# A change to a kernel

A Trainium2 kernel in raw Bass. Each change is traced through the code before it is run; then its result is given, and at the end why.

## The inputs

From the reference program:

~~~python
kernel_name = 'mk_adaln_attn_ffn_d1_seqx_r4_9a31cd'
~~~

The reference program's inputs, by name, type and shape:

~~~text
x: float32 [4, 512, 256]
cond_256: float32 [4, 64]
L0_cond_q_right: float32 [4, 64]
L0_cond_spectral_gate: float32 [1, 1, 1, 64]
L0_attn_Wq: float32 [256, 256]
L0_attn_bq: float32 [256]
L0_attn_Wk: float32 [256, 256]
L0_attn_bk: float32 [256]
L0_attn_Wv: float32 [256, 256]
L0_attn_bv: float32 [256]
L0_cond2_Wq: float32 [256, 256]
L0_cond2_Wk: float32 [256, 256]
L0_cond2_Wv: float32 [256, 256]
L0_cond2_Wo: float32 [256, 256]
L0_cond2_g1w: float32 [256, 64]
L0_cond2_g1b: float32 [256]
L0_cond2_b1w: float32 [256, 64]
L0_cond2_b1b: float32 [256]
L0_cond2_g2w: float32 [256, 64]
L0_cond2_g2b: float32 [256]
L0_cond2_b2w: float32 [256, 64]
L0_cond2_b2b: float32 [256]
L0_cond2_gate_w: float32 [1024, 256]
L0_cond2_hid_w: float32 [1024, 256]
L0_cond2_out_w: float32 [256, 1024]
L0_ffn_weight_int8: int8 [256, 256]
L0_ffn_weight_scale: float32 [256, 1]
L0_ffn_bias: float32 [256]
~~~

## The kernel

This version passes the check below. Parts that the changes do not touch are left out, as marked.

~~~python
from contextlib import ExitStack
import numpy as np
import concourse.bass as bass
from concourse import mybir
ALU = mybir.AluOpType
ACT = mybir.ActivationFunctionType
AX = mybir.AxisListType
F32 = mybir.dt.float32
F32R = mybir.dt.float32r
BF16 = mybir.dt.bfloat16
I32 = mybir.dt.int32
I8 = mybir.dt.int8
P = 128
B, T, D = 4, 512, 256
C = D // P
NT = T // P
HEADS, DH = 16, 16
HG = 4
GROUPS = HEADS // HG
HID = 1024
NF = HID // P
QD = 64
DT = 64
EPS_Q, EPS_N, EPS_S = 1e-8, 1e-6, 1e-5
MASKED = -3e38
ROUND = 1.5 * 2.0 ** 23
RSQRT_SEED = 0x5F3759DF
PARTS = 3
ROWS = DH * 6
SHIFT = 2
M_ORDER = []
for _u in range(HEADS * NT):
    M_ORDER.append(("max", _u))
    if _u % (HG * NT) == 1 and _u > HG * NT:
        M_ORDER.append(("turn", _u // (HG * NT) - 1))
M_ORDER.append(("turn", GROUPS - 1))
NM = len(M_ORDER)
M_TURN = [M_ORDER.index(("turn", g)) for g in range(GROUPS)]
STEPS = GROUPS * NT * 2
Q_AFTER_F = 2
M_BEHIND = {4: (1, 1, 1, 1, 1, 1), 5: (1, 1, 2, 1, 1, 2), 6: (1, 1, 2, 1, 1, 2), 7: (1, 1, 1, 1, 1, 1, 1, 1, 1, 1)}
PRODUCT_AT = 4
M_AHEAD = sum(sum(v) for v in M_BEHIND.values())
DOWN_LAG = 2
WARM = (14, 2, 12, 13, 4, 5, 8, 10, 12, 12, 28)
OUT_ORDER = (3, 0, 1, 2)
OUT_TILES = [(b, m, m == 1 and b != OUT_ORDER[-1]) for b in OUT_ORDER for m in range(C)]
SPREAD_AT = 1
TURN_O = 12
STK = 16 * 6
M_AHEAD_FIRST = 24
M_PER_STEP = [2, 1] * 4 + [2] * 11 + [1] * 13
M_PER_STEP_FIRST = [3] * 8 + [2] * 24
def m_bank(p, first):
    return 4 + p % (4 if first and p < M_AHEAD_FIRST else 2)
def m_schedule(first):
    at, plan = M_AHEAD_FIRST if first else M_AHEAD, []
    for t in range(STEPS):
        n = (M_PER_STEP_FIRST if first else M_PER_STEP)[t]
        plan.append(list(range(at, min(at + n, NM))))
        at = min(at + n, NM)
    return plan
def rotation_tables():
    sl = np.array([[1, -1, -1, -1], [1, 1, -1, 1], [1, 1, 1, -1], [1, -1, 1, 1]], np.float32)
    sr = np.array([[1, -1, -1, -1], [1, 1, 1, -1], [1, -1, 1, 1], [1, 1, -1, 1]], np.float32)
    conj = np.array([1, -1, -1, -1], np.float32)
    sr = sr * np.array([[conj[k ^ j] for j in range(4)] for k in range(4)], np.float32)
    return sl, sr
def build(nc, xT, rot, cst, wa, ba, bv, wq2, wo, wg, wu, wd, gbw, gbb, condT, w8, ws8, onesr, out):
    with ExitStack() as ctx:
        def sb(name, shape, dt=F32, c=ctx):
            return c.enter_context(nc.sbuf_tensor(name, shape, dt))
        def sem(name):
            return ctx.enter_context(nc.semaphore(name))
        pairs = [ctx.enter_context(nc.psum_tensor(f"banks{2 * i}{2 * i + 1}", [P, 2, 512], F32)) for i in range(4)]
        bank = [pairs[i // 2][:, i % 2, :] for i in range(8)]
        w1h, w1l = sb("w1h", [P, C, 3 * D], F32R), sb("w1l", [P, C, 3 * D], F32R)
        mih, mil = sb("mih", [P, C, D], F32R), sb("mil", [P, C, D], F32R)
        w2h, w2l = sb("w2h", [P, C, 3 * D], F32R), sb("w2l", [P, C, 3 * D], F32R)
        woh, wol = sb("woh", [P, C, D], F32R), sb("wol", [P, C, D], F32R)
        wgh, wgl = sb("wgh", [P, C, HID], F32R), sb("wgl", [P, C, HID], F32R)
        wuh, wul = sb("wuh", [P, C, HID], F32R), sb("wul", [P, C, HID], F32R)
        wdh, wdl = sb("wdh", [P, NF, D], F32R), sb("wdl", [P, NF, D], F32R)
        w8b = sb("w8b", [P, C, D], BF16)
        ident = sb("ident", [P, P])
        mask = sb("mask", [P, P])
        onesc = sb("onesc", [P, 2])
        bv16 = sb("bv16", [P, D])
        bqk = sb("bqk", [P, 4])
        gball = sb("gball", [P, B, 8])
# ... lines 91 to 95 left out
        xh, xl = sb("xh", [P, C, T], F32R), sb("xl", [P, C, T], F32R)
        x1b, x3b = sb("x1b", [P, C, T]), sb("x3b", [P, C, T])
        vx = sb("vx", [P, NT, HEADS, 2 * DH])
        onat, oraw = sb("onat", [P, NT, D]), sb("oraw", [P, 2, T])
# ... lines 100 to 106 left out
        def scope(*tensors):
            with ExitStack() as c:
                got = [sb(*t, c=c) for t in tensors]
            return got
# ... lines 111 to 113 left out
        SL = T + 384 + 256 + 128
# ... lines 115 to 123 left out
        ctx.enter_context(nc.sbuf_tensor("region1", [P, 36 * 256], F32))
# ... lines 125 to 128 left out
        ctx.enter_context(nc.sbuf_tensor("region2", [P, 32 * 256], F32))
# ... lines 130 to 132 left out
        ctx.enter_context(nc.sbuf_tensor("region3", [P, 12 * 256], F32))
        x1d = nc.dram_tensor("x1d", [B, P, C, T], F32).ap()
        x3d = nc.dram_tensor("x3d", [B, P, C, T], F32).ap()
        qpd = nc.dram_tensor("qpd", [C, 2, PARTS, P, T], BF16).ap()
        rowd = nc.dram_tensor("rowd", [GROUPS, SHIFT, HG * T], BF16).ap()
# ... lines 138 to 141 left out
        x_in, xh_ok, xl_ok = sem("x_in"), sem("xh_ok"), sem("xl_ok")
        x1_out, x3_out, y_out, re_in = sem("x1_out"), sem("x3_out"), sem("y_out"), [sem(f"re_in{i}") for i in range(3)]
        qkv1_ps, qk1h_ok, qk1l_ok, vt_ok, v1h_ok, v1l_ok = (sem(n) for n in ("qkv1_ps", "qk1h_ok", "qk1l_ok", "vt_ok", "v1h_ok", "v1l_ok"))
        lg_ps, masked_ok, nm1_ok, p1_ok, rz1_ok, ph_ok, pl_ok = (sem(n) for n in ("lg_ps", "masked_ok", "nm1_ok", "p1_ok", "rz1_ok", "ph_ok", "pl_ok"))
# ... lines 146 to 152 left out
        of_ps, oh_ok, ol_ok, wo_ps, x2_ok = (sem(n) for n in ("of_ps", "oh_ok", "ol_ok", "wo_ps", "x2_ok"))
        g_ps, u_ps, sg_ok, hf_ok, swh_ok, swl_ok, d_ps, x3_ok, am_ok = (sem(n) for n in ("g_ps", "u_ps", "sg_ok", "hf_ok", "swh_ok", "swl_ok", "d_ps", "x3_ok", "am_ok"))
        gmax_ok, xs_ok, ra_ok, rb_ok, q8_ok, y_ps, yt_ok, y_ok = (sem(n) for n in ("gmax_ok", "xs_ok", "ra_ok", "rb_ok", "q8_ok", "y_ps", "yt_ok", "y_ok"))
        x1c_ok, y_pool = sem("x1c_ok"), sem("y_pool")
        block = ctx.enter_context(nc.Block())
        def x1_of(b):
            return x1b[:, :, :] if b == B - 1 else xr1[:, b, :, :]
        def x3_of(b):
            return x3b[:, :, :] if b == B - 1 else xr3[:, b, :, :]
        def jcols(j):
            at = sum(T - P * i for i in range(j))
            return at, at + T - P * j
        @block.sync
        def _(sp):
# ... lines 167 to 176 left out
            sp.dma_start(st2[:, :, :], wq2.rearrange("(k p) o -> p k o", p=P)).then_inc(ld_w2, 16)
            sp.dma_start(sto[:, :, :], wo.rearrange("(k p) o -> p k o", p=P)).then_inc(ld_wo, 16)
            sp.dma_start(w8i[:, :, :], w8.rearrange("(k p) o -> p k o", p=P)).then_inc(ld_w8, 16)
            def row(n, g):
                sp.wait_ge(m_ok, n * NM + M_TURN[g] + 1)
                sp.dma_start(rowd[g].rearrange("s (r l) -> r s l", l=P), nb[:, g % 2, :, :]).then_inc(row_out, 16)
                sp.wait_ge(row_out, n * 16 * GROUPS + 16 * (g + 1))
                sp.dma_start(qs[ROWS:ROWS + SHIFT, HG * g:HG * (g + 1), :],
                             rowd[g].rearrange("s (h l) -> s h l", l=T)).then_inc(row_in[g % 2], 16)
            def body(old, new):
                if new is not None:
                    sp.wait_ge(x1_ok, new * 2 + 2)
                    sp.dma_start(x1d[new], x1b[:, :, :]).then_inc(x1_out, 16)
                    for ct in range(C):
                        for op in range(2):
                            sp.wait_ge(qc_ok, new * 4 + 2 * ct + op + 1)
                            sp.dma_start(qpd[ct, op].rearrange("s p t -> p s t"), qp[:, 2 * ct + op, :, :]).then_inc(qp_out[op], 16)
                        for g in (2 * ct, 2 * ct + 1):
                            sp.dma_start(ks[ROWS:ROWS + SHIFT, HG * g:HG * (g + 1), :], onesr).then_inc(stk[g], 16)
                        def stack_rows(op, g):
                            parts = qpd[ct, op].rearrange("s (d h) t -> s d h t", d=DH)[:, :, HG * (g % 2):HG * (g % 2 + 1), :]
                            stack, heads = (qs, ks)[op], slice(HG * g, HG * (g + 1))
                            if op == 0:
                                twice = parts[0:2].rearrange("s d h t -> (s d) h t").unsqueeze(0).broadcast_to([2, 2 * DH, HG, T])
                                sp.dma_start(stack[0:4 * DH, heads, :], twice).then_inc(stk[g], 16)
                            else:
                                for i in range(2):
                                    twice = parts[1 + i:2 + i].broadcast_to([2, DH, HG, T])
                                    sp.dma_start(stack[2 * DH * i:2 * DH * (i + 1), heads, :], twice).then_inc(stk[g], 16)
                            sp.dma_start(stack[4 * DH:ROWS, heads, :], parts[0:3:2]).then_inc(stk[g], 16)
                        sp.wait_ge(qp_out[0], new * 32 + 16 * ct + 16)
                        stack_rows(0, 2 * ct)
                        sp.wait_ge(qp_out[1], new * 32 + 16 * ct + 16)
                        stack_rows(1, 2 * ct)
                        stack_rows(0, 2 * ct + 1)
                        stack_rows(1, 2 * ct + 1)
                    row(new, 0)
                if old is not None and new is not None:
                    sp.wait_ge(x3_ok, old * 2 + 2)
                    sp.dma_start(x3d[old], x3b[:, :, :]).then_inc(x3_out, 16)
                if new is not None:
                    row(new, 1)
                    sp.wait_ge(nrm[0]["hh_ok"], new * 2 + 2)
                    sp.wait_ge(nrm[0]["hl_ok"], new * 2 + 2)
                    nxt = new + 1
                    sp.dma_start(xf[:, :, :], xT[nxt].rearrange("(k p) t -> p k t", p=P)).then_inc(x_in, 16)
                    row(new, 2)
                    row(new, 3)
            body(None, 0)
            with sp.Fori(0, B - 1) as i:
                body(i, i + 1)
            sp.wait_ge(pv_ps, B * STEPS)
            for b in range(B - 1):
                sp.dma_start(xr3[:, b, :, :], x3d[b]).then_inc(re_in[b], 16)
                sp.dma_start(xr1[:, b, :, :], x1d[b]).then_inc(re_in[b], 16)
            for i, (b, m, by_pool) in enumerate(OUT_TILES):
                count = sum(1 for tile in OUT_TILES[:i + 1] if tile[2] == by_pool)
                sp.wait_ge(y_pool if by_pool else y_ok, count)
                sp.dma_start(out[b, P * m:P * (m + 1), :], x1_of(b)[:, m, :]).then_inc(y_out, 16)
            sp.wait_ge(y_out, 16 * B * C)
            sp.wait_ge(x1_out, 16 * B)
            sp.wait_ge(x3_out, 16 * (B - 1))
            sp.wait_ge(x_in, 16 * (B + 1))
        @block.tensor
        def _(pe):
            def mm(o, l, r, start, stop):
                return nc.tensor.matmul(o, l, r, start=start, stop=stop)
            def mm3(o, lh, ll, rh, rl, start, stop):
                mm(o, lh, rh, start, False)
                mm(o, lh, rl, False, False)
                return mm(o, ll, rh, False, stop)
            def norm_sum(k, n, bk):
                s = nrm[k]
                pe.wait_ge(s["sqs_ok"], n + 1)
                for tt in range(NT):
                    last = mm(bank[bk][:, tt:tt + 1], sqr[:, 0, P * tt:P * (tt + 1)], onesc[:, 0:1], True, True)
                last.then_inc(s["sum_ps"], 1)
            def norm_spread(k, n, bk):
                s = nrm[k]
                pe.wait_ge(s["chain"], n * CH + CH)
                for tt in range(NT):
                    last = mm(bank[bk][:, P * tt:P * (tt + 1)], nr[:, tt:tt + 1].broadcast_to([P, P]), ident[:, :], True, True)
                last.then_inc(s["bc_ps"], 1)
            def max_entry(n, p, first):
                bk = bank[m_bank(p, first)]
                before = [i for i in range(p) if m_bank(i, first) == m_bank(p, first)]
                if before:
                    pe.wait_ge(m_ok, n * NM + before[-1] + 1)
                else:
                    pe.wait_ge(vx_ok, n * 2 + p % 2 + 1)
                kind, u = M_ORDER[p]
                if kind == "max":
                    g, c, lt = u // (HG * NT), u % (HG * NT) // NT, u % NT
                    h = HG * g + c
                    if u % (HG * NT) == 0:
                        pe.wait_ge(stk[g], n * STK + STK)
                    mm(bk[:, :], qs[0:ROWS, h, P * lt:P * (lt + 1)], ks[0:ROWS, h, :], True, True).then_inc(m_ps, 1)
                else:
                    pe.wait_ge(m_ok, n * NM + M_ORDER.index(("max", (u + 1) * HG * NT - 1)) + 1)
                    nc.tensor.transpose(bk[0:HG * NT, 0:P], nmx[:, u % 2, :], ident[:, :]).then_inc(m_ps, 1)
            def pv(n, q, between=lambda: None):
                g, mt, pair = q // 8, q % 8 // 2, q % 2
                if q % 8 == 0 and g >= 2:
                    pe.wait_ge(on_ok, n * GROUPS + g - 1)
                for j in range(2):
                    if j == 1:
                        between()
                    c = 2 * pair + j
                    last = mm(bank[6 + g % 2][32 * c:32 * c + 32, :], vx[:, mt, HG * g + c, :], p2[:, q // 2 % 4, c, :],
                              mt == 0, mt == NT - 1)
                last.then_inc(pv_ps, 1)
            def turn_o(n, g):
                pe.wait_ge(oraw_ok, n * GROUPS + g + 1)
                for lt in range(NT):
                    last = nc.tensor.transpose(bank[6 + g % 2][:, P * lt:P * (lt + 1)], oraw[:, g % 2, P * lt:P * (lt + 1)], ident[:, :])
                last.then_inc(ot_ps, 1)
            def keep_warm(n, bk):
                for _ in range(n):
                    mm(bank[bk][:, :], idle[:, 0:P], idle[:, :], True, True)
# ... lines 296 to 305 left out
            def body(old, new):
# ... lines 307 to 365 left out
                if new is not None:
# ... lines 367 to 373 left out
                    for jt in range(NT):
# ... lines 375 to 379 left out
                        for m in range(C):
                            last = mm3(bank[4 + m][:, P * jt:T], v1h[:, jt, P * m:P * (m + 1)], v1l[:, jt, P * m:P * (m + 1)],
                                       ph[:, a:b], pl[:, a:b], False, jt == NT - 1)
                            if jt == NT - 1:
                                last.then_inc(x1_ps, 1)
                else:
                    norm_spread(1, old, 6)
                    keep_warm(WARM[9], 4)
                def down(f, slot, half=range(C)):
                    pe.wait_ge(swh_ok, old * NF + f + 1)
                    pe.wait_ge(swl_ok, old * NF + f + 1)
                    for m in half:
                        last = mm3(bank[6 + m][:, :], wdh[:, f, P * m:P * (m + 1)], wdl[:, f, P * m:P * (m + 1)],
                                   swh[:, f % 3, :], swl[:, f % 3, :], f == 0, f == NF - 1)
                        if m == C - 1:
                            last.then_inc(d_ps, 1)
                        m_behind(min(f + DOWN_LAG, NF - 1), slot + m)
                if old is not None:
                    if new is None or not isinstance(old, int):
                        pe.wait_ge(su_pool, SU_POOL)
                ahead = iter(range(M_AHEAD))
                def m_behind(f, slot):
                    if new is not None and old is not None and f in M_BEHIND and slot < len(M_BEHIND[f]):
                        for _ in range(M_BEHIND[f][slot]):
                            max_entry(new, next(ahead), False)
                def qk2(u):
                    op, ct = u % 2, u // 2
                    if u >= 2:
                        pe.wait_ge(r_ok, new * 4 + u - 1)
                    c0 = D * op + P * ct
                    for kt in range(C):
                        if u == 0:
                            pe.wait_ge(nrm[0]["hh_ok"], new * 2 + kt + 1)
                            pe.wait_ge(nrm[0]["hl_ok"], new * 2 + kt + 1)
                        last = mm3(bank[4 + u % 2][:, :], w2h[:, kt, c0:c0 + P], w2l[:, kt, c0:c0 + P],
                                   h1h[:, kt, :], h1l[:, kt, :], kt == 0, kt == C - 1)
                    last.then_inc(qkv2_ps, 1)
                for f in range(NF):
                    for j, (wh, wl, s) in enumerate(((wgh, wgl, g_ps), (wuh, wul, u_ps))):
                        if old is not None and f >= 2:
                            pe.wait_ge(sg_ok if j == 0 else hf_ok, old * NF + f - 1)
                        for kt in range(C):
                            if old is not None:
# ... lines 423 to 450 left out
                    if old is not None and f >= DOWN_LAG:
                        down(f - DOWN_LAG, 4, range(1) if between else range(C))
                    if between:
                        qk2(2)
# ... lines 455 to 458 left out
                            pe.wait_ge(r_ok, new * 4 + 3 + vv)
                            for j in range(2):
                                tt = 2 * vv + j
                                for kt in range(C):
                                    last = mm3(bank[4 + vv][:, D * j:D * (j + 1)], h1h[:, kt, P * tt:P * (tt + 1)], h1l[:, kt, P * tt:P * (tt + 1)],
                                               w2h[:, kt, 2 * D:3 * D], w2l[:, kt, 2 * D:3 * D], kt == 0, kt == C - 1)
                            last.then_inc(qkv2_ps, 1)
                if old is not None:
                    down(NF - 2, 6)
                    down(NF - 1, 8)
                if new is None:
                    return
                if old is None:
                    for p in range(M_AHEAD_FIRST):
                        max_entry(new, p, True)
                if old is not None:
                    pe.wait_ge(hf_ok, old * NF + NF)
                plan = m_schedule(old is None)
                for t in range(STEPS):
                    g, mt, pair = t // 8, t % 8 // 2, t % 2
                    if t % 8 == 0:
                        pe.wait_ge(row_in[g % 2], new * 32 + 16 * (g // 2 + 1))
                    if t >= 2:
                        pe.wait_ge(exp_ok, new * STEPS + t - 1)
                    entries = iter(plan[t])
                    def one_max():
                        p = next(entries, None)
                        if p is not None:
                            max_entry(new, p, old is None)
                    for j in range(2):
                        h = HG * g + 2 * pair + j
                        last = mm(bank[2 * (t % 2) + j][:, :], ks[:, h, P * mt:P * (mt + 1)], qs[:, h, :], True, True)
                        if j == 0 and t % 2 == 1:
                            one_max()
                    last.then_inc(st_ps, 1)
                    if t % 2 == 0:
                        one_max()
                    if t == 2 and old is not None:
                        pe.wait_ge(x3_ok, old * 2 + 2)
                    if t >= 2:
                        pv(new, t - 2, one_max if t % 2 == 0 else lambda: None)
                    for _ in plan[t]:
                        one_max()
                    if t >= TURN_O and (t - TURN_O) % 8 == 0:
                        turn_o(new, (t - TURN_O) // 8)
                pe.wait_ge(exp_ok, new * STEPS + STEPS - 1)
                pv(new, STEPS - 2)
            body(None, 0)
            with pe.Fori(0, B - 1) as i:
                body(i, i + 1)
            body(B - 1, None)
            keep_warm(WARM[10], 4)
            for i, b in enumerate(OUT_ORDER):
                pe.wait_ge(q8_ok, i + 1)
                for m in range(C):
                    for kt in range(C):
                        last = mm(bank[2 * i + m][:, :], w8b[:, kt, P * m:P * (m + 1)], q8[:, b, kt, :], kt == 0, kt == C - 1)
                    last.then_inc(y_ps, 1)
        @block.scalar
        def _(act):
            def copy(o, i):
                return nc.scalar.activation(o, i, ACT.Copy)
            act.wait_ge(x_in, 16)
            copy(xh[:, :, :], xf[:, :, :]).then_inc(xh_ok, 1)
            act.wait_ge(su_dve, SU_MI)
            copy(mih[:, :, :], mi_[:, :, :]).then_inc(su_act, 1)
            for i, (c0, c1, ct) in enumerate(W1_PIECES):
                act.wait_ge(su_pe, 1 + i)
                copy(w1h[:, ct, c0:c1], bank[4 + i][:, 0:c1 - c0]).then_inc(su_act, 1)
            act.wait_ge(ld_w2, 16)
            copy(w2h[:, :, :], st2[:, :, :]).then_inc(su_act, 1)
            act.wait_ge(ld_wo, 16)
            copy(woh[:, :, :], sto[:, :, :]).then_inc(su_act, 1)
            def body(old, new):
                if old is not None:
                    act.wait_ge(pv_ps, old * STEPS + STEPS)
# ... lines 535 to 547 left out
                if old is not None:
                    for m in range(C):
                        act.wait_ge(x2_ok, old * 2 + m + 1)
                        nc.scalar.activation(sqr[:, m, :], x3b[:, m, :], ACT.Square).then_inc(nrm[1]["sq_ok"], 1)
                if new is not None:
                    def scaled(jt):
                        a, b = jcols(jt)
                        act.wait_ge(rz1_ok, new * NT + jt + 1)
                        nc.scalar.activation(ph[:, a:b], pf[:, a:b], ACT.Copy, scale=rz1[:, jt:jt + 1]).then_inc(ph_ok, 1)
# ... lines 557 to 566 left out
                def norm_high(k, n, gb, high):
                    for ct in range(C):
                        act.wait_ge(nrm[k]["hf_ok"], n * 2 + ct + 1)
                        nc.scalar.activation(high[:, ct, :], xf[:, ct, :], ACT.Identity, bias=gb[:, 2 + ct:3 + ct]).then_inc(nrm[k]["hh_ok"], 1)
# ... lines 571 to 576 left out
                def silu(f):
                    act.wait_ge(g_ps, old * NF + f + 1)
                    if f >= 2:
                        act.wait_ge(hf_ok, old * NF + f - 1)
                    nc.scalar.activation(sg[:, f % 2, :], bank[2 * (f % 2)][:, :], ACT.Silu).then_inc(sg_ok, 1)
                def high(f):
                    act.wait_ge(hf_ok, old * NF + f + 1)
                    if f >= 3:
                        act.wait_ge(d_ps, old * NF + f - 2)
                    copy(swh[:, f % 3, :], hf[:, f % 2, :]).then_inc(swh_ok, 1)
                for f in range(NF):
                    if f == Q_AFTER_F and new is not None:
                        norm_high(0, new, gb1, h1h)
                    if old is not None:
                        silu(f)
                        if f >= 1:
                            high(f - 1)
                    if new is None:
                        b, m = (f // C + B - 1) % B, f % C
                        if b != B - 1:
                            act.wait_ge(re_in[b], 32)
                        x1 = x1_of(b)[:, m, :]
                        nc.scalar.activation(x1, x1, ACT.Identity, bias=sc8[:, 2 + m:3 + m]).then_inc(x1c_ok, 1)
                    if f == Q_AFTER_F and new is not None:
                        def second(u):
                            act.wait_ge(r_ok, new * 4 + u + 1)
                            copy(qp[:, u, 1, :], sqr[:, u % 2, :]).then_inc(qb_ok, 1)
                        for u in range(4):
                            act.wait_ge(qkv2_ps, new * 6 + u + 1)
                            copy(qp[:, u, 2 * (u % 2), :], bank[4 + u % 2][:, :]).then_inc(qa_ok, 1)
                            second(u)
                        for vv in range(2):
                            act.wait_ge(qkv2_ps, new * 6 + 5 + vv)
                            copy(vx[:, 2 * vv:2 * vv + 2, :, 0:DH],
                                 bank[4 + vv][:, :].rearrange("p (t h d) -> p t h d", t=2, d=DH)).then_inc(vx_ok, 1)
                if old is not None:
                    high(NF - 1)
                if new is None:
                    return
                for t in range(STEPS):
                    act.wait_ge(st_ps, new * STEPS + t + 1)
                    if t >= 8:
                        act.wait_ge(pv_ps, new * STEPS + t - 7)
                    pair = t % 2
                    nc.scalar.activation(p2[:, t // 2 % 4, 2 * pair:2 * pair + 2, :], pairs[pair][:, :, :], ACT.Exp, scale=0.25).then_inc(exp_ok, 1)
                    if t >= 10 and (t - 10) % 8 == 0:
                        g = (t - 10) // 8
                        act.wait_ge(pv_ps, new * STEPS + 8 * g + 8)
                        copy(oraw[:, g % 2, :], bank[6 + g % 2][:, :]).then_inc(oraw_ok, 1)
                    if t == 20:
                        act.wait_ge(x_in, new * 16 + 32)
                        copy(xh[:, :, :], xf[:, :, :]).then_inc(xh_ok, 1)
            body(None, 0)
            with act.Fori(0, B - 1) as i:
                body(i, i + 1)
            body(B - 1, None)
            act.wait_ge(xs_ok, 3)
            n = 0
            for i, (b, m, by_pool) in enumerate(OUT_TILES):
                if by_pool:
                    act.wait_ge(y_ps, i + 1)
                    if n >= 2:
                        act.wait_ge(y_pool, n - 1)
                    nc.scalar.activation(yt[:, n % 2, :], bank[i][:, :], ACT.Copy, scale=rzos[0][:, m:m + 1]).then_inc(yt_ok, 1)
                    n += 1
        @block.vector
        def _(dve):
            def tt(o, a, b, op):
                return nc.vector.tensor_tensor(o, a, b, op)
            def rsqrt(x, y, s, base):
                w = x.shape[1]
                nc.vector.tensor_scalar(y.bitcast(I32), x.bitcast(I32), -0.5, float(RSQRT_SEED), ALU.mult, ALU.add).then_inc(s, 1)
                at = base + 1
                for _ in range(3):
                    dve.wait_ge(s, at)
                    tt(nsq[:, 0:w], y, y, ALU.mult).then_inc(s, 1)
                    dve.wait_ge(s, at + 1)
                    nc.vector.scalar_tensor_tensor(nt_[:, 0:w], nsq[:, 0:w], -0.5, x, ALU.mult, ALU.mult).then_inc(s, 1)
                    dve.wait_ge(s, at + 2)
                    nc.vector.scalar_tensor_tensor(y, nt_[:, 0:w], 1.5, y, ALU.add, ALU.mult).then_inc(s, 1)
                    at = at + 3
                return at
            def norm_rsqrt(k, n, bk):
                s = nrm[k]
                dve.wait_ge(s["sum_ps"], n + 1)
                nc.vector.tensor_scalar(nxs, bank[bk][:, 0:NT], 1.0 / D, EPS_N, ALU.mult, ALU.add).then_inc(s["chain"], 1)
                dve.wait_ge(s["chain"], n * CH + 1)
                rsqrt(nxs, nr, s["chain"], n * CH + 1)
            def norm_apply(k, n, bk, src, gb):
                s = nrm[k]
                if k == 0:
                    dve.wait_ge(x1_ok, n * 2 + 2)
                dve.wait_ge(s["gb_ok"], n + 1)
                dve.wait_ge(s["bc_ps"], n + 1)
                for ct in range(C):
                    nc.vector.scalar_tensor_tensor(xf[:, ct, :], src[:, ct, :], gb[:, ct:ct + 1], bank[bk][:, :],
                                                   ALU.mult, ALU.mult).then_inc(s["hf_ok"], 1)
            def norm_low(k, n, gb, high, low):
                s = nrm[k]
                for ct in range(C):
                    dve.wait_ge(s["hh_ok"], n * 2 + ct + 1)
                    nc.vector.scalar_tensor_tensor(low[:, ct, :], xf[:, ct, :], gb[:, 2 + ct:3 + ct], high[:, ct, :].bitcast(F32),
                                                   ALU.add, ALU.subtract).then_inc(s["hl_ok"], 1)
            def normalise(n, g):
                dve.wait_ge(ot_ps, n * GROUPS + g + 1)
                rzo = rzos[g % 2]
                o = bank[6 + g % 2][:, :].rearrange("p (t c e) -> p t c e", t=NT, c=HG)
                nc.vector.reciprocal(rzo.rearrange("p (t c e) -> p t c e", t=NT, e=1), o[:, :, :, DH:DH + 1]).then_inc(rzo_ok, 1)
                dve.wait_ge(rzo_ok, n * GROUPS + g + 1)
                tt(onat[:, :, HG * DH * g:HG * DH * (g + 1)].rearrange("p t (c e) -> p t c e", c=HG), o[:, :, :, 0:DH],
                   rzo.rearrange("p (t c e) -> p t c e", t=NT, e=1).broadcast_to([P, NT, HG, DH]), ALU.mult).then_inc(on_ok, 1)
            def max_entry(n, p, first):
                dve.wait_ge(m_ps, n * NM + p + 1)
                bk = bank[m_bank(p, first)]
                kind, u = M_ORDER[p]
                if kind == "max":
                    i = u % (HG * NT)
                    nc.vector.tensor_reduce(nmx[:, u // (HG * NT) % 2, i:i + 1], bk[:, :], AX.X, ALU.max, negate=True).then_inc(m_ok, 1)
                else:
                    if u >= 2:
                        dve.wait_ge(row_out, n * 16 * GROUPS + 16 * (u - 1))
                    nc.vector.tensor_copy(nb[:, u % 2, 0, :], bk[0:HG * NT, 0:P]).then_inc(nb_ok, 1)
                    dve.wait_ge(nb_ok, n * GROUPS + u + 1)
                    tt(nb[:, u % 2, 1, :], bk[0:HG * NT, 0:P], nb[:, u % 2, 0, :], ALU.subtract).then_inc(m_ok, 1)
            nc.vector.memset(idle[:, :], 0.0).then_inc(idle_ok, 1)
            k = [0]
            def done(ins):
                ins.then_inc(su_dve, 1)
                k[0] += 1
                return k[0]
            def step(ins):
                dve.wait_ge(su_dve, done(ins))
# ... lines 709 to 714 left out
            dve.wait_ge(su_dve, square)
            sums = done(nc.vector.tensor_reduce(norms, quats.rearrange("p (a k) -> p a k", k=4), AX.X, ALU.add))
            dve.wait_ge(su_dve, lr)
            signed = done(tt(L, L, sign, ALU.mult))
            dve.wait_ge(su_dve, sums)
            floor = done(nc.vector.tensor_scalar(norms, norms, EPS_Q, None, ALU.add))
            dve.wait_ge(su_dve, signed)
            done(nc.vector.tensor_reduce(coef, L.rearrange("p (a k) -> p a k", k=4), AX.X, ALU.add))
            dve.wait_ge(su_dve, floor)
            step(tt(norms[:, 0:1], norms[:, 0:1], norms[:, 1:2], ALU.mult))
# ... lines 725 to 729 left out
            assert k[0] == SU_MT
            step(tt(coef[:, 0:8], coef[:, 0:8], diag, ALU.add))
            step(tt(mi_[:, :, :].rearrange("p k (j d) -> p (k j) d", d=QD), delta.unsqueeze(1).broadcast_to([P, 8, QD]),
                    coef[:, 0:8].unsqueeze(2).broadcast_to([P, 8, QD]), ALU.mult))
# ... lines 734 to 751 left out
            def body(old, new):
                def low1(u):
                    dve.wait_ge(qk1h_ok, new * 4 + u + 1)
                    nc.vector.scalar_tensor_tensor(q1l[:, u, :], bank[u][:, :], bqk[:, u:u + 1], q1h[:, u, :].bitcast(F32),
                                                   ALU.add, ALU.subtract).then_inc(qk1l_ok, 1)
                if new is not None:
                    if old is not None:
# ... lines 759 to 771 left out
                if new is not None:
                    for vv in range(2):
                        dve.wait_ge(qkv1_ps, new * 6 + 5 + vv)
                        nc.vector.scalar_tensor_tensor(vt[:, 2 * vv:2 * vv + 2, :], bank[4 + vv][:, :].rearrange("p (t d) -> p t d", d=D), 1.0 / 16,
                                                       bv16[:, :].unsqueeze(1).broadcast_to([P, 2, D]), ALU.mult, ALU.add).then_inc(vt_ok, 1)
                if old is not None:
                    for m in range(C):
                        dve.wait_ge(wo_ps, old * 2 + m + 1)
                        tt(x3b[:, m, :], bank[6 + m][:, :], x1b[:, m, :], ALU.add).then_inc(x2_ok, 1)
                def column_max(jt):
                    dve.wait_ge(lg_ps, new * NT + jt + 1)
                    tt(bank[jt][:, 0:P], bank[jt][:, 0:P], mask[:, :], ALU.add).then_inc(masked_ok, 1)
                    dve.wait_ge(masked_ok, new * NT + jt + 1)
                    nc.vector.tensor_reduce(nm1[:, jt:jt + 1], bank[jt][:, 0:T - P * jt], AX.X, ALU.max, negate=True).then_inc(nm1_ok, 1)
                def column_sum(jt):
                    dve.wait_ge(p1_ok, new * NT + jt + 1)
                    nc.vector.reciprocal(rz1[:, jt:jt + 1], z1[:, jt:jt + 1]).then_inc(rz1_ok, 1)
                def low_p(jt):
                    a, b = jcols(jt)
                    dve.wait_ge(ph_ok, new * NT + jt + 1)
                    nc.vector.scalar_tensor_tensor(pl[:, a:b], pf[:, a:b], rz1[:, jt:jt + 1], ph[:, a:b].bitcast(F32),
                                                   ALU.mult, ALU.subtract).then_inc(pl_ok, 1)
                if new is not None:
                    column_max(0)
                if old is not None:
                    dve.wait_ge(nrm[1]["sq_ok"], old * 2 + 2)
                    tt(sqr[:, 0, :], sqr[:, 0, :], sqr[:, 1, :], ALU.add).then_inc(nrm[1]["sqs_ok"], 1)
                if new is not None:
                    column_max(1)
                    column_max(2)
                    column_sum(0)
                    column_max(3)
                    column_sum(1)
                    low_p(0)
                if old is not None:
                    norm_rsqrt(1, old, 6)
                if new is not None:
                    column_sum(2)
                    low_p(1)
                    column_sum(3)
                if new is None:
                    dve.wait_ge(xl_ok, B + 1)
                if old is not None:
                    norm_apply(1, old, 6, x3b, gb2)
                if new is not None:
                    low_p(2)
                    low_p(3)
                if old is not None:
                    norm_low(1, old, gb2, h2h, h2l)
                def product(f):
                    dve.wait_ge(sg_ok, old * NF + f + 1)
                    dve.wait_ge(u_ps, old * NF + f + 1)
                    if f >= 2:
                        dve.wait_ge(swh_ok, old * NF + f - 1)
                        dve.wait_ge(swl_ok, old * NF + f - 1)
                    tt(hf[:, f % 2, :], bank[2 * (f % 2) + 1][:, :], sg[:, f % 2, :], ALU.mult).then_inc(hf_ok, 1)
                if new is not None:
                    dve.wait_ge(nrm[0]["sq_ok"], new * 2 + 1)
                    nc.vector.tensor_copy(x1b[:, 0, :], bank[4][:, :]).then_inc(x1_ok, 1)
                    dve.wait_ge(nrm[0]["sq_ok"], new * 2 + 2)
                    tt(sqr[:, 0, :], sqr[:, 0, :], sqr[:, 1, :], ALU.add).then_inc(nrm[0]["sqs_ok"], 1)
                    nc.vector.tensor_copy(x1b[:, 1, :], bank[5][:, :]).then_inc(x1_ok, 1)
                if old is None:
                    dve.wait_ge(su_pe, 1 + len(W1_PIECES))
                    dve.wait_ge(ld_gb, 16 * 3)
                    tt(gball[:, :, :], bank[7][:, 0:32].rearrange("p (i b) -> p b i", b=B), gbbt[:, :].unsqueeze(1).broadcast_to([P, B, 8]), ALU.add).then_inc(su_dve, 1)
                    dve.wait_ge(su_dve, SU_ALL + 1)
                    nc.vector.tensor_copy(gb1[:, :], gball[:, 0, 0:4]).then_inc(nrm[0]["gb_ok"], 1)
                ahead = iter(range(M_AHEAD))
                def m_behind(f, a, b):
                    if new is not None and old is not None and f in M_BEHIND:
                        for _ in range(sum(M_BEHIND[f][a:b])):
                            max_entry(new, next(ahead), False)
                for f in range(NF):
                    m_behind(f, 0, PRODUCT_AT)
                    if old is not None:
                        product(f)
                    if f == 0 and new is not None:
                        norm_rsqrt(0, new, 4)
                    if f == 1 and new is not None:
                        norm_apply(0, new, 4, x1b, gb1)
                        norm_low(0, new, gb1, h1h, h1l)
                    if f == Q_AFTER_F and new is not None:
                        def third(u):
                            dve.wait_ge(qb_ok, new * 4 + u + 1)
                            dve.wait_ge(r_ok, new * 4 + u + 1)
                            tt(qp[:, u, 2 - 2 * (u % 2), :], sqr[:, u % 2, :], qp[:, u, 1, :], ALU.subtract).then_inc(qc_ok, 1)
                        for u in range(4):
                            dve.wait_ge(qa_ok, new * 4 + u + 1)
                            if u >= 2:
                                dve.wait_ge(qb_ok, new * 4 + u - 1)
                                dve.wait_ge(qc_ok, new * 4 + u - 1)
                            tt(sqr[:, u % 2, :], bank[4 + u % 2][:, :], qp[:, u, 2 * (u % 2), :], ALU.subtract).then_inc(r_ok, 1)
                            if u == 1:
                                third(0)
                                third(1)
                        third(2)
                        third(3)
                    m_behind(f, PRODUCT_AT, None)
                if old is None:
                    for p in range(M_AHEAD_FIRST):
                        max_entry(new, p, True)
                if old is not None:
                    dve.wait_ge(d_ps, old * NF + NF)
                    for m in range(C):
                        tt(x3b[:, m, :], bank[6 + m][:, :], x3b[:, m, :], ALU.add).then_inc(x3_ok, 1)
                def largest():
                    dve.wait_ge(x3_ok, old * 2 + 2)
                    nc.vector.tensor_reduce(acur, x3b[:, :, :], AX.XY, ALU.max, apply_absolute_value=True).then_inc(am_ok, 1)
                    dve.wait_ge(am_ok, old * 2 + 1)
                    tt(amax, amax, acur, ALU.max).then_inc(am_ok, 1)
                if new is None:
                    largest()
                    return
                plan = m_schedule(old is None)
                for t in range(STEPS):
                    for p in plan[t]:
                        max_entry(new, p, old is None)
                    if t > TURN_O and (t - TURN_O) % 8 == 1:
                        normalise(new, (t - TURN_O) // 8)
                    if t == STEPS - 8 and old is not None:
                        largest()
                dve.wait_ge(x1_out, new * 16 + 16)
                if old is not None:
                    dve.wait_ge(x3_out, old * 16 + 16)
            body(None, 0)
            with dve.Fori(0, B - 1) as i:
                body(i, i + 1)
            body(B - 1, None)
            dve.wait_ge(gmax_ok, 1)
            nc.vector.tensor_scalar(xsc, gmax, 1.0 / 127, EPS_S, ALU.mult, ALU.max).then_inc(xs_ok, 1)
            dve.wait_ge(xs_ok, 1)
            nc.vector.reciprocal(xinv, xsc).then_inc(xs_ok, 1)
            nc.vector.tensor_scalar(rzos[0][:, 0:2], sc8[:, 0:2], xsc, None, ALU.mult).then_inc(xs_ok, 1)
            dve.wait_ge(xs_ok, 3)
            def scale_and_round(k):
                b = OUT_ORDER[k]
                x = x3_of(b)
                if b != B - 1:
                    dve.wait_ge(re_in[b], 32)
                nc.vector.tensor_scalar(x, x, xinv, ROUND, ALU.mult, ALU.add).then_inc(ra_ok, 1)
            def whole(k):
                dve.wait_ge(ra_ok, k + 1)
                b = OUT_ORDER[k]
                nc.vector.tensor_scalar(q8[:, b, :, :], x3_of(b), ROUND, 127.0, ALU.subtract, ALU.min).then_inc(rb_ok, 1)
            def clamp(k):
                dve.wait_ge(rb_ok, k + 1)
                b = OUT_ORDER[k]
                nc.vector.tensor_scalar(q8[:, b, :, :], q8[:, b, :, :], -128.0, None, ALU.max).then_inc(q8_ok, 1)
            def finish(i):
                b, m, _ = OUT_TILES[i]
                x1 = x1_of(b)[:, m, :]
                dve.wait_ge(x1c_ok, B * C)
                dve.wait_ge(y_ps, i + 1)
                nc.vector.scalar_tensor_tensor(x1, bank[i][:, :], rzos[0][:, m:m + 1], x1, ALU.mult, ALU.add).then_inc(y_ok, 1)
            def finish_batch(k):
                for i in range(C * k, C * (k + 1)):
                    if not OUT_TILES[i][2]:
                        finish(i)
# ... lines 931 to 940 left out
        def _(pool):
            def low(o, a, b):
                return nc.gpsimd.tensor_tensor(o, a, b, ALU.subtract)
            stage = [x3b[:, 0, :], x3b[:, 1, :]]
            chunks = []
            for w, wh, wl in ((wg, wgh, wgl), (wu, wuh, wul)):
                for kt in range(C):
                    for c in range(HID // 512):
                        chunks.append((w[P * kt:P * (kt + 1), 512 * c:512 * (c + 1)], wh[:, kt, 512 * c:512 * (c + 1)], wl[:, kt, 512 * c:512 * (c + 1)], None))
            for f in range(0, NF, 2):
                chunks.append((wd[P * f:P * (f + 2), :].rearrange("(f p) o -> p f o", p=P), wdh[:, f:f + 2, :], wdl[:, f:f + 2, :], D))
            def load(i):
                dst = stage[i % 2] if chunks[i][3] is None else stage[i % 2].rearrange("p (f o) -> p f o", o=D)
                pool.dma_start(dst, chunks[i][0]).then_inc(ld_st[i % 2], 16)
            nc.gpsimd.memset(vx[:, :, :, :], 1.0).then_inc(su_pool, 1)
# ... lines 956 to 963 left out
            def split(i):
                pool.wait_ge(ld_st[i % 2], 16 * (i // 2 + 1))
                _, wh, wl, dd = chunks[i]
                src = stage[i % 2] if dd is None else stage[i % 2].rearrange("p (f o) -> p f o", o=D)
                nc.gpsimd.tensor_scalar(wh, src, 0.0, 1.0, ALU.add, ALU.mult).then_inc(su_pool, 1)
                pool.wait_ge(su_pool, SU_POOL_W8 + 1 + 2 * i)
                low(wl, src, wh.bitcast(F32)).then_inc(su_pool, 1)
                if i + 2 < len(chunks):
                    pool.wait_ge(su_pool, SU_POOL_W8 + 2 + 2 * i)
                    load(i + 2)
            def body(old, new):
                if new is not None:
                    for vv in range(2):
                        pool.wait_ge(v1h_ok, new * 2 + vv + 1)
                        low(v1l[:, 2 * vv:2 * vv + 2, :], vt[:, 2 * vv:2 * vv + 2, :], v1h[:, 2 * vv:2 * vv + 2, :].bitcast(F32)).then_inc(v1l_ok, 1)
                for f in range(NF):
                    if old is not None and f >= 1:
                        low_h(old, f - 1)
                if old is not None:
                    low_h(old, NF - 1)
                if new is not None:
                    if old is None:
                        for i in range(len(chunks)):
                            split(i)
                    pool.wait_ge(xh_ok, new + 2)
                    low(xl[:, :, :], xf[:, :, :], xh[:, :, :].bitcast(F32)).then_inc(xl_ok, 1)
            def low_h(old, f):
                pool.wait_ge(swh_ok, old * NF + f + 1)
                low(swl[:, f % 3, :], hf[:, f % 2, :], swh[:, f % 3, :].bitcast(F32)).then_inc(swl_ok, 1)
            body(None, 0)
# ... lines 994 to 999 left out
            for b, m, by_pool in OUT_TILES:
                if by_pool:
# ... lines 1002 to 1004 left out
                    pool.wait_ge(yt_ok, n)
                    nc.gpsimd.tensor_tensor(x1, x1, yt[:, (n - 1) % 2, :], ALU.add).then_inc(y_pool, 1)
CH = 11
SU_MT = 19
SU_MI = 21
# ... lines 1010 to 1012 left out
SU_ALL = 29
SU_POOL_W8 = 3
SU_POOL = SU_POOL_W8 + 2 * 12
W1_PIECES = [(c0, c1, ct) for c0, c1 in ((0, 2 * D), (2 * D, 3 * D)) for ct in range(C)]
def kernel(**inputs):
# ... lines 1018 to 1066 left out
    args = [nc.dram_tensor(n, a.shape, mybir.dt.from_np(a.dtype), kind="ExternalInput").ap() for n, a in arrays.items()]
    out = nc.dram_tensor("out", (B, D, T), F32, kind="ExternalOutput").ap()
# ... lines 1069 to 1072 left out
~~~

## The check

Each version is built for the chip and then run in the instruction-level simulator with its race detector on. The run must end, and the outputs must be finite and agree with the reference within bounds. A version can fail by a data race, a semaphore race, a deadlock, NaN or inf, wrong values, a read of memory that it has not written, or a refusal by the build. The simulator fills memory that was never written with NaN and refuses most reads of bytes that still belong to an earlier tile. The race detector takes semaphore waits and drains, with what follows from them, as order. Queue order serves between TensorE's matmuls and transposes, except in the row-tile case below; on another engine it does not order a compute instruction's write after an earlier compute instruction's read, whatever the distance. It also counts as data races, when nothing orders them, two engines on one PSUM bank and 32-partition quadrant, reads included; two matmuls from different row tiles of one tiling mode into one bank and quadrant; and two Pool instructions in which different Q7 cores both read or both write the same 16 partitions, the cores being counted from each operand's start partition. A wait on an engine's compute instruction covers its earlier compute instructions. Most reads of SBUF or PSUM bytes last written under another tensor's name are refused, padding included.

## Change 1, to the kernel above

~~~diff
--- before.py
+++ after.py
@@ -39,18 +39,20 @@
 STEPS = GROUPS * NT * 2
 Q_AFTER_F = 2
 M_BEHIND = {4: (1, 1, 1, 1, 1, 1), 5: (1, 1, 2, 1, 1, 2), 6: (1, 1, 2, 1, 1, 2), 7: (1, 1, 1, 1, 1, 1, 1, 1, 1, 1)}
-PRODUCT_AT = 4
+PRODUCT_AT = 3
 M_AHEAD = sum(sum(v) for v in M_BEHIND.values())
 DOWN_LAG = 2
 WARM = (14, 2, 12, 13, 4, 5, 8, 10, 12, 12, 28)
 OUT_ORDER = (3, 0, 1, 2)
 OUT_TILES = [(b, m, m == 1 and b != OUT_ORDER[-1]) for b in OUT_ORDER for m in range(C)]
 SPREAD_AT = 1
+X3_AT = (0, 3)
 TURN_O = 12
+X_AT = 12
 STK = 16 * 6
-M_AHEAD_FIRST = 24
-M_PER_STEP = [2, 1] * 4 + [2] * 11 + [1] * 13
-M_PER_STEP_FIRST = [3] * 8 + [2] * 24
+M_AHEAD_FIRST = 27
+M_PER_STEP = [2, 1, 2, 1, 2, 1, 2, 1, 2, 2, 2, 2, 3, 2, 3, 2, 2, 2, 3, 1, 1, 2, 1, 1] + [2] * 8
+M_PER_STEP_FIRST = [3, 3, 3, 3, 3, 3, 4, 3, 2, 2, 2, 2, 2, 1, 2, 1, 2, 2, 2, 3, 2, 3, 2, 2] + [2] * 8
 def m_bank(p, first):
     return 4 + p % (4 if first and p < M_AHEAD_FIRST else 2)
 def m_schedule(first):
@@ -211,11 +213,11 @@
                         stack_rows(0, 2 * ct + 1)
                         stack_rows(1, 2 * ct + 1)
                     row(new, 0)
+                if new is not None:
+                    row(new, 1)
                 if old is not None and new is not None:
                     sp.wait_ge(x3_ok, old * 2 + 2)
                     sp.dma_start(x3d[old], x3b[:, :, :]).then_inc(x3_out, 16)
-                if new is not None:
-                    row(new, 1)
                     sp.wait_ge(nrm[0]["hh_ok"], new * 2 + 2)
                     sp.wait_ge(nrm[0]["hl_ok"], new * 2 + 2)
                     nxt = new + 1
@@ -493,8 +495,8 @@
                     last.then_inc(st_ps, 1)
                     if t % 2 == 0:
                         one_max()
-                    if t == 2 and old is not None:
-                        pe.wait_ge(x3_ok, old * 2 + 2)
+                    if t in (2, 10) and old is not None:
+                        pe.wait_ge(x3_ok, old * 2 + (1 if t == 2 else 2))
                     if t >= 2:
                         pv(new, t - 2, one_max if t % 2 == 0 else lambda: None)
                     for _ in plan[t]:
@@ -623,7 +625,7 @@
                         g = (t - 10) // 8
                         act.wait_ge(pv_ps, new * STEPS + 8 * g + 8)
                         copy(oraw[:, g % 2, :], bank[6 + g % 2][:, :]).then_inc(oraw_ok, 1)
-                    if t == 20:
+                    if t == X_AT:
                         act.wait_ge(x_in, new * 16 + 32)
                         copy(xh[:, :, :], xf[:, :, :]).then_inc(xh_ok, 1)
             body(None, 0)
@@ -809,14 +811,12 @@
                     column_sum(2)
                     low_p(1)
                     column_sum(3)
+                    low_p(2)
+                    low_p(3)
                 if new is None:
                     dve.wait_ge(xl_ok, B + 1)
                 if old is not None:
                     norm_apply(1, old, 6, x3b, gb2)
-                if new is not None:
-                    low_p(2)
-                    low_p(3)
-                if old is not None:
                     norm_low(1, old, gb2, h2h, h2l)
                 def product(f):
                     dve.wait_ge(sg_ok, old * NF + f + 1)
@@ -871,22 +871,26 @@
                 if old is None:
                     for p in range(M_AHEAD_FIRST):
                         max_entry(new, p, True)
-                if old is not None:
-                    dve.wait_ge(d_ps, old * NF + NF)
-                    for m in range(C):
-                        tt(x3b[:, m, :], bank[6 + m][:, :], x3b[:, m, :], ALU.add).then_inc(x3_ok, 1)
+                def down_added(m):
+                    if m == 0:
+                        dve.wait_ge(d_ps, old * NF + NF)
+                    tt(x3b[:, m, :], bank[6 + m][:, :], x3b[:, m, :], ALU.add).then_inc(x3_ok, 1)
                 def largest():
                     dve.wait_ge(x3_ok, old * 2 + 2)
                     nc.vector.tensor_reduce(acur, x3b[:, :, :], AX.XY, ALU.max, apply_absolute_value=True).then_inc(am_ok, 1)
                     dve.wait_ge(am_ok, old * 2 + 1)
                     tt(amax, amax, acur, ALU.max).then_inc(am_ok, 1)
                 if new is None:
+                    for m in range(C):
+                        down_added(m)
                     largest()
                     return
                 plan = m_schedule(old is None)
                 for t in range(STEPS):
                     for p in plan[t]:
                         max_entry(new, p, old is None)
+                    if old is not None and t in X3_AT:
+                        down_added(X3_AT.index(t))
                     if t > TURN_O and (t - TURN_O) % 8 == 1:
                         normalise(new, (t - TURN_O) // 8)
                     if t == STEPS - 8 and old is not None:
~~~

### Trace

1. The hunks, in order.
- Constants: `PRODUCT_AT` 4→3, new `X3_AT = (0, 3)` and `X_AT = 12`, `M_AHEAD_FIRST` 24→27, both per-step tables. These touch banks 4-7, m_ps, m_ok, nmx, nb.
- SP: `row(new, 1)` now precedes the x3d store. It touches nb, rowd, qs, row_out, row_in[1].
- PE: the x3_ok wait is split, value +1 at t=2 and +2 at t=10. It guards banks 6 and 7.
- ACT: the xh copy moves from t=20 to t=12.
- DVE: `low_p(2)` and `low_p(3)` precede `norm_apply(1)`.
- DVE: the two x3b additions move into the step loop, at t=0 and t=3.

2. Positions in M_ORDER. Max 0..17 sit at 0..17, turn0 at 18, max 18..33 at 19..34, turn1 at 35, max 34..49 at 36..51, turn2 at 52, max 50..63 at 53..66, turn3 at 67. NM=68. M_AHEAD = 6+8+8+10 = 32.

3. Do the tables cover everything in time?
- Steady, from 32: t0 takes 32,33; t1 34; t2 35,36; by t7 12 entries are taken, by t11 20. t12 takes 52,53,54, and t18 takes 66,67 (cap).
- First, from 27: t0 27-29, t1 30-32, t2 33-35; by t7 25 are taken. t8 takes 52,53; by t15 39; t16 takes 66,67.
- PE needs row 1 at t=8, row 2 at t=16 and row 3 at t=24. The turns come at t2, t12 and t18 in steady bodies, and t2, t8 and t16 in the first, so each precedes its use. Both plans reach 68.

4. M_AHEAD_FIRST=27 is no multiple of four. Is the bank switch safe? Entries 24, 25, 26 use banks 4, 5, 6. Entry 27 goes to bank 4+27%2=5, last before it is 25, so PE waits m_ok≥26. Entry 28 uses bank 4, last is 24, wait ≥25. Entry 29 uses bank 5, last is 27, wait ≥28. DVE computes the same bank through `m_bank(p, first)`.

5. Entry 26 leaves a DVE read of bank 6, and `pv(new, 0)` writes bank 6 at t=2. With old None no x3_ok wait stands there. Does anything order them? Entry 29 is in plan[0], so PE has waited m_ok≥28 at t=0, which covers entry 26 (count 27). Bank 7's last is entry 23, covered as well. Closed by `pe.wait_ge(m_ok, n * NM + before[-1] + 1)`.

6. nmx and nb slots. Max 32 (position 33) writes nmx slot 0, which the turn0 transpose (18) read. DVE has received m_ps for 18, so the read is over. turn2 writes nb slot 0 after `row_out` ≥ n*64+16, the row 0 store; turn3 waits +32, the row 1 store. In the first body turn2 comes at t8, when SP has no obstacle to finishing row 0.

7. row_in sharing. Rows 0 and 2 share row_in[0]. Row 2's DMA needs m_ok 53, and PE issues that entry at t8 or t12, after passing its g=0 wait at t=0. Rows 1 and 3 share row_in[1]; turn3 comes at t16 or t18, after the wait at t=8. No wait can be met by mixed increments.

8. SP order. `row(new, 1)` waits m_ok ≥ n*68+36, given by DVE at t=2. Before that DVE needs only m_ps and d_ps, and the row 0 and stack DMAs were issued earlier. Then SP waits x3_ok old*2+2 (DVE t=3). The write goes to qs rows 96-97, heads 4-7. Earlier PE readers of those rows belong to the previous body's attention, while current max matmuls read `qs[0:ROWS]` only. No cycle and no overlap.

9. The split x3 wait. At t=0 DVE handles 32 and 33, waits d_ps, and reads bank 6 for m=0. PE reaches its t=2 wait having issued those entries without needing later ones. pv for q=0..7 writes bank 6+0 only, so +1 suffices. Bank 7 is first written by pv(8), at t=10, after the +2 wait. DVE gives +2 at t=3 after entry 37. Does another PE write hit bank 7 earlier? Steady max entries use banks 4 and 5, turn_o(0) at t=12 uses bank 6, scores use banks 0-3. The gap is closed.

10. x3b around the additions. The write of x3b[:,m] follows norm_apply's reads through hf_ok, ACT, PE and then d_ps. SP's store waits for both additions, `largest` at t=24 waits x3_ok+2, and DVE's x3_out wait at the body's end protects the next rewrite. With new None both additions run before `largest()`.

11. The xh copy at t=12. It waits x_in ≥ new*16+32; new=0 gives 32, the initial load plus the one in body(None,0). SP issues that load after steps at t=2/3 and hh_ok/hl_ok, none needing ACT past t=12. PE's t=14 waits exp_ok for step 13, which is merely later. PE's qkv1 reads of xh in this body precede st_ps. Pool follows through xh_ok, and its xl write has the same PE history behind it.

12. low_p(2), low_p(3) earlier. They wait ph_ok, given by ACT's scaled(jt) after rz1_ok, which column_sum(3) has already given. Could ACT be stuck on norm_apply's hf_ok first? The calls of scaled are left out, but the printed block holding it precedes the definition of `norm_high`, the waiter on hf_ok. PE's norm_spread(1) depends on the chain, completed before column_sum(2). pl's earlier neighbours are written at the same stage. norm_low(1) still follows all low_p calls and waits hh_ok. The aliasing lines are left out; nothing printed contradicts it.

13. PRODUCT_AT=3. For f=5 the slots are (1,1,2,1,1,2); DVE now takes four entries, then product, then four. Could PE need an entry after product before sending u_ps? The g/u lines are left out, but the printed `down(f - DOWN_LAG, 4, ...)` begins at slot 4, leaving slots 0-3 for the g/u part. Slot 3's entry, index 4 within f, waits for index 2 within f, which DVE handles before product. f=7 has one per slot: index 3 waits index 1. Slot 4 onwards comes after u. down(7) needs product(7), which no longer waits even on slot 3. The turn0 entry at 18 needs only m_ok 16. No cycle.

14. Tail of the attention. Banks 4/5 reuse in the next body: PE's q=24 wait on on_ok (n*4+2) covers DVE t=21, when all 68 entries are done.

15. Weighing. The riskiest new access is pv(0) on bank 6 in the first body, beside the DVE read of entry 26; the m_ok≥28 wait of entry 29 closes it. Next is bank 7, closed by the wait at t=10. Residual doubt lies in the left-out g/u slot placement and scaled calls. A pass is forecast.

Verdict before the run: it passes the check (chance of passing: 90 in 100).

### Result

The version deadlocked.

~~~text
DeadlockException: Deadlock detected!
simulate(): machine quiescent with 23 timeline(s) still parked — deadlock:
  Core 0: DVE waits for PE, PE waits for ACT, ACT waits for SP, SP waits for DVE.
  The program has branches, so an instruction said to be still to come may never run.
  Core 0: DVE is stuck at I-3080 (TensorReduce, kernel.py:696): m_ps (Sem168) is 65 and must be >= 66. PE I-740 (Matmult, kernel.py:245) would add 1, but 
~~~

## Trying a fix

DVE's `m_ps` 65 of 66 is entry 65 of the first body (n = 0), which the first-body table puts in t=15. PE reaches it only after `exp_ok` 14, given by ACT's step 13. ACT has done step 12's Exp and now waits at `t == X_AT` for `x_in` 32. The message is cut; these two waits are recounted. The SP hunk removed the second `if new is not None:` together with `row(new, 1)`, so the `hh_ok`/`hl_ok` waits, the xf load and rows 2 and 3 fell under `if old is not None and new is not None:`. `body(None, 0)` skips them: `x_in` stays at 16, and SP goes on to `x1_ok` 4, which DVE must give. The repair has to give those lines back their guard, keeping row 1 before the store. Moving `X_AT` back would supply neither load nor rows. The regrouped DVE guards stay right.

~~~diff
--- before.py
+++ after.py
@@ -219,4 +219,5 @@
                     sp.wait_ge(x3_ok, old * 2 + 2)
                     sp.dma_start(x3d[old], x3b[:, :, :]).then_inc(x3_out, 16)
+                if new is not None:
                     sp.wait_ge(nrm[0]["hh_ok"], new * 2 + 2)
                     sp.wait_ge(nrm[0]["hl_ok"], new * 2 + 2)
~~~

The first body again issues the xf load and rows 2 and 3, so `x_in` reaches 32 for ACT's step 12 and the final totals 16 * (B + 1) and 64 row stores hold. Row 1 needs only entry 35, which DVE reaches at t=2, so no new cycle forms. The loop bodies emit the same sequence as before the patch. What remains is a fault that the deadlock hid, in the moved `low_p` calls or the g/u slots, whose lines are partly left out. Chance of passing: 88 in 100.

The patched version passed the check.

The run confirms that restoring the guard ends the deadlock; the patched version was not run on a chip. It cures the fault and gives up no part of the change, row 1 still preceding the x3d store. The forecast's "64 row stores" is false: GROUPS times B gives 16 stores, 64 is the rise of `row_out` per body, and no final wait counts it. The other hunks passed together, so none is proven alone.

## Why change 1 failed

The deciding rule is in the code: wherever a wait is reached, the increments that it counts must have come, or must still come from instructions that do not themselves depend on that wait. Before the change, the second `if new is not None:` gave `body(None, 0)` the load of `xf` and rows 2 and 3, whatever `old` was. Without those rows, PE at t=16 would also lack row 2 on `row_in[0]` (not run alone). The same waits would hang a chip; not run there.

The trace in hindsight. Step 1 described the SP hunk only as "`row(new, 1)` now precedes the x3d store" and missed that the deleted `if new is not None:` also governed the lines after it. Step 11 then closed on "the initial load plus the one in body(None,0)", a load that no longer exists when `old` is None. Putting old=None, new=0 into the new SP body would have shown that it ends after `row(new, 1)`.

Steps 3, 6 and 7 recounted turns and row semaphores while assuming that rows 2 and 3 are still stored and reloaded in the first body. Step 8's "No cycle" looked only at the earlier part of SP's body. The patched version makes those assumptions hold again.

Step 11 also misplaces a wait: PE's t=14 needs `exp_ok` 13, the Exp of step 12; the Exp of step 13 is needed at t=15. The entry totals of step 3 are right.

Step 13 gives one count too low. In a loop body entry 18 uses bank 4, as entry 16 did, so `before[-1]` makes PE wait for `m_ok` 17 of that body, not only 16. DVE handles entry 16 before `product(6)`, so this wait adds no cycle.

To carry over. When a diff deletes or moves a conditional header, list every following line that it governed, context lines included, and run the peeled first body (`old` None) and last body (`new` None) to see which increments vanish while their waits on other engines remain.
